# A change to a kernel

A Trainium2 kernel in raw Bass. Each change is traced through the code before it is run; then its result is given, and at the end why.

## The inputs

From the reference program:

~~~python
kernel_name = 'mk_xattn_seq_d1_seqx_r2_d3dc25'
_drawn_inputs = setup_inputs
def setup_inputs(seed: int=0):
    np.random.seed(seed)
    _w = jnp.asarray
    def _rec_inputs():
        import jax
        import jax.numpy as jnp
        _rk = jax.random.key(seed)
        x = -0.0003929 + 0.9999 * jax.random.normal(jax.random.fold_in(_rk, 1), (8, 512, 1024), jnp.float32)
        _lenS = 512 - jax.random.randint(jax.random.fold_in(_rk, 7), (8,), 0, max(1, 512 // 4) + 1, jnp.int32)
        _lenS2 = 512 - jax.random.randint(jax.random.fold_in(_rk, 8), (8,), 0, max(1, 512 // 4) + 1, jnp.int32)
        _ctx_2048P = jax.random.normal(jax.random.fold_in(_rk, 11), (8, 16, 1024), jnp.float32)
        _ctx_2048c = jax.random.dirichlet(jax.random.fold_in(_rk, 511), 0.3 * jnp.ones((16,), jnp.float32), (8, 512))
        _ctx_2048t = jnp.einsum('bsk,bkd->bsd', _ctx_2048c, _ctx_2048P)
        _ctx_2048t = _ctx_2048t * jax.lax.rsqrt(jnp.mean(jnp.square(_ctx_2048t)) + 1e-12) * 0.953939
        ctx_2048 = 2.81802e-05 + 1.00001 * (_ctx_2048t + 0.3 * jax.random.normal(jax.random.fold_in(_rk, 611), (8, 512, 1024), jnp.float32))
        return (x, ctx_2048)
    x, ctx_2048 = _rec_inputs()
    def _L0_xattn_setup():
        import jax, jax.numpy as jnp
        import numpy as np
        B, C1, C2, N = (8, 512, 512, 1024)
        D = C2 // 8
        key = jax.random.key(seed)
        ks = jax.random.split(key, 8)
        s1 = 1.0 / np.sqrt(C1)
        s2 = 1.0 / np.sqrt(C2)
        return {'x1': jax.random.normal(ks[0], (B, C1, N), jnp.float32), 'x2': jax.random.normal(ks[1], (B, C2, N), jnp.float32), 'Wq': jax.random.uniform(ks[2], (D, C1), jnp.float32, -s1, s1), 'bq': jax.random.uniform(ks[3], (D,), jnp.float32, -s1, s1), 'Wk': jax.random.uniform(ks[4], (D, C2), jnp.float32, -s2, s2), 'bk': jax.random.uniform(ks[5], (D,), jnp.float32, -s2, s2), 'Wv': jax.random.uniform(ks[6], (C1, C2), jnp.float32, -s2, s2), 'bv': jax.random.uniform(ks[7], (C1,), jnp.float32, -s2, s2)}
    _L0_xattn_all = _L0_xattn_setup()
    _L0_xattn_in = {k: v for k, v in _L0_xattn_all.items() if k in ('Wq', 'bq', 'Wk', 'bk', 'Wv', 'bv')}
    del _L0_xattn_all
    return {'x': x, 'ctx_2048': ctx_2048, 'L0_xattn_Wq': _L0_xattn_in['Wq'], 'L0_xattn_bq': _L0_xattn_in['bq'], 'L0_xattn_Wk': _L0_xattn_in['Wk'], 'L0_xattn_bk': _L0_xattn_in['bk'], 'L0_xattn_Wv': _L0_xattn_in['Wv'], 'L0_xattn_bv': _L0_xattn_in['bv']}
def setup_inputs(seed=0):
    import zlib
    import numpy as np
    out = dict(_drawn_inputs(seed))
    spreads = {}
    factors = {'L0_xattn_bq': 2.746, 'L0_xattn_bk': 8.0}
    for name, (base, spread) in spreads.items():
        noise = np.random.default_rng([zlib.crc32(name.encode()), seed]).standard_normal(out[name].shape)
        drawn = base * np.exp(spread * noise) if base else spread * noise
        out[name] = jnp.asarray(drawn.astype(out[name].dtype))
    for name, factor in factors.items():
        out[name] = (out[name] * factor).astype(out[name].dtype)
    return out
~~~

## The kernel

This version passes the check below.

~~~python
from contextlib import ExitStack
import concourse.bass as bass
from concourse import mybir
F32 = mybir.dt.float32
F32R = mybir.dt.float32r
ACT = mybir.ActivationFunctionType
ALU = mybir.AluOpType
AX_X = mybir.AxisListType.X
B, C, N, D = 8, 512, 1024, 64
P = 128
KT = C // P
CT = C // P
MT = N // P
HALVES = 2
NH = N // HALVES
NT = NH // P
ST = HALVES * NT
OG = HALVES * CT
ACC = MT + OG
BANKS = 4
OUTS = 4
Q = 32
NQ = P // Q
PAIRS = MT // 2
DVE_PAIRS = PAIRS // 2 + PAIRS
MOVED = NQ * NQ * 16
def build(nc, x1_d, x2_d, wq_d, bq_d, wk_d, bk_d, wv_d, bv_d, out_d):
    with ExitStack() as ctx:
        def sb(name, shape, dt):
            return ctx.enter_context(nc.sbuf_tensor(name, shape, dt))
        def psum(name, shape):
            return ctx.enter_context(nc.psum_tensor(name, shape, F32))
        def sem(name):
            return ctx.enter_context(nc.semaphore(name))
        stage = sb("stage", [P, KT, N], F32)
        xs_hi = sb("xs_hi", [P, KT, N], F32R)
        xs_lo = sb("xs_lo", [P, KT, N], F32R)
        vt_hi = sb("vt_hi", [P, MT, C], F32R)
        vt_lo = sb("vt_lo", [P, MT, C], F32R)
        probs = sb("probs", [P, 2, N], F32)
        blocks = sb("blocks", [P, N // Q, NT, Q], F32)
        pt_raw = sb("pt_raw", [P, MT, NH], F32)
        pt_hi = sb("pt_hi", [P, MT, NH], F32R)
        pt_lo = sb("pt_lo", [P, MT, NH], F32R)
        q_st = sb("q_st", [P, N], F32R)
        k_hh = sb("k_hh", [P, N], F32R)
        k_ll = sb("k_ll", [P, N], F32R)
        cross = sb("cross", [D, N], F32)
        full = sb("full", [D, N], F32)
        o_sb = sb("o_sb", [P, OUTS, NH], F32)
        wv_hi = sb("wv_hi", [P, KT, C], F32R)
        wv_lo = sb("wv_lo", [P, KT, C], F32R)
        wq_s = sb("wq_s", [P, KT, P], F32R)
        wk_s = sb("wk_s", [P, KT, P], F32R)
        ident = sb("ident", [P, P], F32)
        bias_q = sb("bias_q", [D, 1], F32)
        bias_k = sb("bias_k", [D, 1], F32)
        bias_v = sb("bias_v", [P, CT], F32)
        negmax = sb("negmax", [P, ST], F32)
        rowsum = sb("rowsum", [P, ST], F32)
        inv = sb("inv", [P, ST], F32)
        wv_raw = pt_raw[:, 0:KT, :]
        wq_raw = pt_raw[:, KT, 0:KT * D].rearrange("p (k d) -> p k d", d=D)
        wk_raw = pt_raw[:, KT, KT * D:2 * KT * D].rearrange("p (k d) -> p k d", d=D)
        x0_raw = blocks[:].rearrange("p (k a) t r -> p k (a t r)", k=KT)
        x0_hi = pt_hi[:].rearrange("p (k a) n -> p k (a n)", k=KT)
        x0_lo = pt_lo[:].rearrange("p (k a) n -> p k (a n)", k=KT)
        acc_ps = psum("acc_ps", [P, BANKS, NH])
        s_ps = psum("s_ps", [P, 2, 2, NH])
        s_wk = sem("s_wk")
        s_wq = sem("s_wq")
        s_bk = sem("s_bk")
        s_bqv = sem("s_bqv")
        s_wv = [sem(f"s_wv_{k}") for k in range(KT)]
        s_x0 = [sem(f"s_x0_{k}") for k in range(KT)]
        s_in = [sem(f"s_in_{k}") for k in range(KT)]
        s_res = [sem(f"s_res_{i}") for i in range(OUTS)]
        s_out = [sem(f"s_out_{i}") for i in range(OUTS)]
        s_moved = sem("s_moved")
        s_zero = sem("s_zero")
        s_ident = sem("s_ident")
        s_wkhi = sem("s_wkhi")
        s_wklo = sem("s_wklo")
        s_wqhi = sem("s_wqhi")
        s_wqlo = sem("s_wqlo")
        s_wvhi = sem("s_wvhi")
        s_wvlo = sem("s_wvlo")
        s_x1hi = sem("s_x1hi")
        s_x1lo_e = sem("s_x1lo_e")
        s_x1lo_o = sem("s_x1lo_o")
        s_x2hi = sem("s_x2hi")
        s_x2lo = sem("s_x2lo")
        s_x2lo_last = sem("s_x2lo_last")
        s_q = sem("s_q")
        s_k = sem("s_k")
        s_qcross = sem("s_qcross")
        s_kcross = sem("s_kcross")
        s_qsum = sem("s_qsum")
        s_ksum = sem("s_ksum")
        s_qhi = sem("s_qhi")
        s_qlo = sem("s_qlo")
        s_khi = sem("s_khi")
        s_klo = sem("s_klo")
        s_s = sem("s_s")
        s_max = sem("s_max")
        s_exp = sem("s_exp")
        s_inv = sem("s_inv")
        s_norm = sem("s_norm")
        s_blk = sem("s_blk")
        s_phi = sem("s_phi")
        s_plo = sem("s_plo")
        s_plo_odd = sem("s_plo_odd")
        s_used = sem("s_used")
        s_v = sem("s_v")
        s_vhi = sem("s_vhi")
        s_o = sem("s_o")
        s_acc = sem("s_acc")
        block = ctx.enter_context(nc.Block())
        def turned(t):
            return s_ps[:, t % 2, :, :].rearrange("p a (m r) -> p (a m) r", r=Q)
        def pt_tile(pt, t):
            return pt.rearrange("p m (i t r) -> p t (m i) r", i=NQ, t=NT)[:, t, :, :]
        def half_of(b, h):
            return b * HALVES + h
        @block.sync
        def _(sp):
            def load(src, b, k):
                sp.dma_start(stage[:, k, :], src[b, k * P:(k + 1) * P, :]).then_inc(s_in[k], 16)
            def residual(b, h, c):
                sp.dma_start(o_sb[:, c, :],
                             x1_d[b, c * P:(c + 1) * P, h * NH:(h + 1) * NH]).then_inc(s_res[c], 16)
            def next_residual(b, h, c):
                sp.wait_ge(s_out[c], half_of(b, h) * 16)
                residual(b, h, c)
            def store(b, h, c):
                sp.wait_ge(s_acc, b * ACC + BANKS + MT + h * CT + c + 1)
                sp.dma_start(out_d[b, c * P:(c + 1) * P, h * NH:(h + 1) * NH],
                             o_sb[:, c, :]).then_inc(s_out[c], 16)
            def move(b, h, quadrants=range(NQ)):
                if 0 in quadrants:
                    sp.wait_ge(s_blk, half_of(b, h) * NT + NT)
                for i in quadrants:
                    src = blocks[i * Q:(i + 1) * Q, :, :, :].rearrange("p (m j) t r -> p j m (t r)", j=NQ)
                    for j in range(NQ):
                        sp.dma_start(pt_raw[j * Q:(j + 1) * Q, :, i * P:(i + 1) * P],
                                     src[:, j, :, :]).then_inc(s_moved, 16)
            def next_x2(b, k):
                sp.wait_ge((s_x1lo_e, s_x1lo_o)[k % 2], b * 2 + k // 2 + 1)
                load(x2_d, b, k)
            def batch(b, last):
                nb = b + 1
                if not last:
                    for k in range(KT - 1):
                        sp.wait_ge(s_x2lo, b * (KT - 1) + k + 1)
                        load(x1_d, nb, k)
                    sp.wait_ge(s_x2lo_last, b + 1)
                    load(x1_d, nb, KT - 1)
                move(b, 1, range(0, 2))
                if not last:
                    next_x2(nb, 0)
                move(b, 1, range(2, NQ))
                if not last:
                    for k in range(1, KT):
                        next_x2(nb, k)
                store(b, 0, 0)
                store(b, 0, 1)
                next_residual(b, 1, 0)
                for c in (2, 3):
                    store(b, 0, c)
                    next_residual(b, 1, c - 1)
                store(b, 1, 0)
                next_residual(b, 1, 3)
                for c in range(1, CT):
                    store(b, 1, c)
                    if not last:
                        next_residual(nb, 0, c - 1)
                if not last:
                    move(nb, 0)
                    next_residual(nb, 0, CT - 1)
            for k in range(KT):
                load(x2_d, 0, k)
                if k == 0:
                    sp.dma_start(wk_raw, wk_d.rearrange("(k p) d -> p k d", p=P)).then_inc(s_wk, 16)
            for k in range(KT):
                sp.dma_start(wv_raw[:, k, :], wv_d[k * P:(k + 1) * P, :]).then_inc(s_wv[k], 16)
            sp.dma_start(wq_raw, wq_d.rearrange("(k p) d -> p k d", p=P)).then_inc(s_wq, 16)
            for k in range(KT):
                sp.dma_start(x0_raw[:, k, :], x1_d[0, k * P:(k + 1) * P, :]).then_inc(s_x0[k], 16)
                if k == 0:
                    sp.dma_start(bias_k[:], bk_d.rearrange("(d a) -> d a", a=1)).then_inc(s_bk, 16)
            sp.dma_start(bias_q[:], bq_d.rearrange("(d a) -> d a", a=1)).then_inc(s_bqv, 16)
            sp.dma_start(bias_v[:], bv_d.rearrange("(p c) -> p c", p=P)).then_inc(s_bqv, 16)
            for c in range(CT):
                residual(0, 0, c)
            with sp.Fori(0, B - 1) as b:
                batch(b, False)
            batch(B - 1, True)
            for i in range(OUTS):
                sp.wait_ge(s_out[i], 16 * B * HALVES)
        @block.gpsimd
        def _(pool):
            def low(out, src, hi):
                return nc.gpsimd.tensor_tensor(out, src, hi.bitcast(F32), ALU.subtract)
            nc.gpsimd.memset(ident[:], 0.0).then_inc(s_zero, 1)
            pool.wait_ge(s_zero, 1)
            nc.gpsimd.affine_select(out=ident[:], in_=ident[:], compare_op=ALU.not_equal, fill=1.0, base=0,
                                    pattern=[[-1, P]], channel_multiplier=1).then_inc(s_ident, 1)
            pool.wait_ge(s_wqhi, 1)
            low(wq_s[:, :, D:2 * D], wq_raw, wq_s[:, :, 0:D]).then_inc(s_wqlo, 1)
            for k in (0, 2):
                pool.wait_ge(s_x1hi, k + 1)
                low(x0_lo[:, k, :], x0_raw[:, k, :], x0_hi[:, k, :]).then_inc(s_x1lo_e, 1)
            def p_lo(b, j):
                pool.wait_ge(s_phi, half_of(b, 0) * PAIRS + j + 1)
                low(pt_lo[:, 2 * j:2 * j + 2, :], pt_raw[:, 2 * j:2 * j + 2, :],
                    pt_hi[:, 2 * j:2 * j + 2, :]).then_inc(s_plo_odd, 1)
            with pool.Fori(0, B - 1) as b:
                for k in (0, 2):
                    pool.wait_ge(s_x1hi, b * KT + KT + k + 1)
                    low(xs_lo[:, k, :], stage[:, k, :], xs_hi[:, k, :]).then_inc(s_x1lo_e, 1)
                for k in range(KT - 1):
                    pool.wait_ge(s_x2hi, b * KT + KT + k + 1)
                    low(xs_lo[:, k, :], stage[:, k, :], xs_hi[:, k, :]).then_inc(s_x2lo, 1)
                p_lo(b + 1, 1)
                p_lo(b + 1, 3)
        @block.scalar
        def _(act):
            def copy(out, in_):
                return nc.scalar.activation(out, in_, ACT.Copy)
            def round_x1(b, k):
                act.wait_ge(s_in[k], b * 32)
                copy(xs_hi[:, k, :], stage[:, k, :]).then_inc(s_x1hi, 1)
            def round_x2(b, k):
                act.wait_ge(s_in[k], b * 32 + 16)
                copy(xs_hi[:, k, :], stage[:, k, :]).then_inc(s_x2hi, 1)
            def cross_rows(slot):
                return copy(cross[:], s_ps[D:2 * D, slot, :, :].rearrange("p a n -> p (a n)"))
            def q_cross(b):
                act.wait_ge(s_q, b + 1)
                cross_rows(0).then_inc(s_qcross, 1)
            def q_high(b):
                act.wait_ge(s_qsum, b + 1)
                copy(q_st[0:D, :], full[:]).then_inc(s_qhi, 1)
            def k_cross(b):
                act.wait_ge(s_k, b + 1)
                cross_rows(1).then_inc(s_kcross, 1)
            def k_high(b):
                act.wait_ge(s_ksum, b + 1)
                for half in range(2):
                    copy(k_hh[half * D:(half + 1) * D, :], full[:]).then_inc(s_khi, 1)
            def exp(b, t, first=False):
                act.wait_ge(s_max, b * ST + t + 1)
                if not first:
                    act.wait_ge(s_blk, b * ST + t - 1)
                nc.scalar.activation(probs[:, t % 2, :], s_ps[:, t % 2, :, :].rearrange("p a n -> p (a n)"),
                                     ACT.Exp, bias=negmax[:, t:t + 1],
                                     accum_out=rowsum[:, t:t + 1]).then_inc(s_exp, 1)
            def v_hi(b, m):
                act.wait_ge(s_v, b * MT + m + 1)
                copy(vt_hi[:, m, :], acc_ps[:, m % BANKS, :]).then_inc(s_vhi, 1)
            def p_hi(b, h, j):
                if j == 0:
                    act.wait_ge(s_moved, half_of(b, h) * MOVED)
                if j < PAIRS - 1:
                    act.wait_ge(s_used, half_of(b, h) * (PAIRS - 1) - (PAIRS - 1) + j + 1)
                else:
                    act.wait_ge(s_o, half_of(b, h) * CT)
                copy(pt_hi[:, 2 * j:2 * j + 2, :], pt_raw[:, 2 * j:2 * j + 2, :]).then_inc(s_phi, 1)
            def v_phase(b):
                v_hi(b, 1)
                exp(b, 4)
                v_hi(b, 2)
                exp(b, 5)
                v_hi(b, 3)
                p_hi(b, 0, 0)
                p_hi(b, 0, 1)
                v_hi(b, 4)
                p_hi(b, 0, 2)
                p_hi(b, 0, 3)
                v_hi(b, 5)
                exp(b, 6)
                v_hi(b, 6)
                v_hi(b, 7)
            def batch(b, last):
                nb = b + 1
                if not last:
                    round_x1(nb, 0)
                    round_x1(nb, 1)
                exp(b, 7)
                if not last:
                    round_x1(nb, 2)
                    round_x1(nb, 3)
                    q_cross(nb)
                    round_x2(nb, 0)
                    q_high(nb)
                p_hi(b, 1, 0)
                if not last:
                    round_x2(nb, 1)
                p_hi(b, 1, 1)
                if not last:
                    round_x2(nb, 2)
                p_hi(b, 1, 2)
                p_hi(b, 1, 3)
                if not last:
                    round_x2(nb, 3)
                if last:
                    return
                k_cross(nb)
                k_high(nb)
                for t in range(NT):
                    exp(nb, t)
                v_hi(nb, 0)
                v_phase(nb)
            def first_p_hi(t):
                act.wait_ge(s_blk, t + 1)
                copy(pt_tile(pt_hi, t), turned(t)).then_inc(s_phi, 1)
            for k in range(KT):
                act.wait_ge(s_in[k], 16)
                copy(xs_hi[:, k, :], stage[:, k, :]).then_inc(s_x2hi, 1)
                if k == 0:
                    act.wait_ge(s_wk, 16)
                    copy(wk_s[:, :, 0:D], wk_raw).then_inc(s_wkhi, 1)
            for k in range(KT):
                act.wait_ge(s_wv[k], 16)
                copy(wv_hi[:, k, :], wv_raw[:, k, :]).then_inc(s_wvhi, 1)
            k_cross(0)
            act.wait_ge(s_wq, 16)
            copy(wq_s[:, :, 0:D], wq_raw).then_inc(s_wqhi, 1)
            for k in range(KT):
                if k == KT - 1:
                    v_hi(0, 0)
                act.wait_ge(s_x0[k], 16)
                copy(x0_hi[:, k, :], x0_raw[:, k, :]).then_inc(s_x1hi, 1)
            v_hi(0, 1)
            k_high(0)
            q_cross(0)
            v_hi(0, 2)
            q_high(0)
            v_hi(0, 3)
            exp(0, 0, first=True)
            exp(0, 1, first=True)
            v_hi(0, 4)
            first_p_hi(0)
            first_p_hi(1)
            v_hi(0, 5)
            exp(0, 2)
            exp(0, 3)
            v_hi(0, 6)
            first_p_hi(2)
            first_p_hi(3)
            exp(0, 4)
            v_hi(0, 7)
            exp(0, 5)
            exp(0, 6)
            with act.Fori(0, B - 1) as b:
                batch(b, False)
            batch(B - 1, True)
        @block.vector
        def _(dve):
            def sub(out, a, hi):
                return nc.vector.tensor_tensor(out, a, hi.bitcast(F32), ALU.subtract)
            def join(bias, slot):
                return nc.vector.scalar_tensor_tensor(
                    out=full[:], in0=s_ps[0:D, slot, :, :].rearrange("p a n -> p (a n)"), scalar=bias[:, 0:1],
                    in1=cross[:], op0=ALU.add, op1=ALU.add)
            def q_sum(b):
                dve.wait_ge(s_qcross, b + 1)
                join(bias_q, 0).then_inc(s_qsum, 1)
            def q_low(b):
                dve.wait_ge(s_qhi, b + 1)
                sub(q_st[D:2 * D, :], full[:], q_st[0:D, :]).then_inc(s_qlo, 1)
            def k_sum(b):
                dve.wait_ge(s_kcross, b + 1)
                join(bias_k, 1).then_inc(s_ksum, 1)
            def k_low(b):
                for half in range(2):
                    dve.wait_ge(s_khi, b * 2 + half + 1)
                    sub(k_ll[half * D:(half + 1) * D, :], full[:], k_hh[0:D, :]).then_inc(s_klo, 1)
            def low_x1(b, k):
                dve.wait_ge(s_x1hi, b * KT + k + 1)
                sub(xs_lo[:, k, :], stage[:, k, :], xs_hi[:, k, :]).then_inc(s_x1lo_o, 1)
            def low_x2(b, k):
                dve.wait_ge(s_x2hi, b * KT + k + 1)
                return sub(xs_lo[:, k, :], stage[:, k, :], xs_hi[:, k, :])
            def neg_max(b, t):
                dve.wait_ge(s_s, b * ST + t + 1)
                nc.vector.tensor_reduce(negmax[:, t:t + 1], s_ps[:, t % 2, :, :].rearrange("p a n -> p (a n)"),
                                        AX_X, ALU.max, negate=True).then_inc(s_max, 1)
            def normalise(b, t):
                dve.wait_ge(s_exp, b * ST + t + 1)
                nc.vector.reciprocal(inv[:, t:t + 1], rowsum[:, t:t + 1]).then_inc(s_inv, 1)
                dve.wait_ge(s_inv, b * ST + t + 1)
                nc.vector.tensor_scalar(probs[:, t % 2, :], probs[:, t % 2, :], inv[:, t:t + 1], None,
                                        ALU.mult).then_inc(s_norm, 1)
            def turn(b, t, first=False):
                h, i = t // NT, t % NT
                if i == 0 and not first:
                    dve.wait_ge(s_moved, half_of(b, h) * MOVED - MOVED)
                dve.wait_ge(s_norm, b * ST + t + 1)
                nc.vector.transpose(blocks[:, :, i, :],
                                    probs[:, t % 2, :].rearrange("p (j r) -> p j r", r=Q)).then_inc(s_blk, 1)
            def v_lo(b, m):
                dve.wait_ge(s_vhi, b * MT + m + 1)
                sub(vt_lo[:, m, :], acc_ps[:, m % BANKS, :], vt_hi[:, m, :]).then_inc(s_acc, 1)
            def p_lo(b, h, j):
                dve.wait_ge(s_phi, half_of(b, h) * PAIRS + j + 1)
                sub(pt_lo[:, 2 * j:2 * j + 2, :], pt_raw[:, 2 * j:2 * j + 2, :],
                    pt_hi[:, 2 * j:2 * j + 2, :]).then_inc(s_plo, 1)
            def out(b, h, c):
                dve.wait_ge(s_o, b * OG + h * CT + c + 1)
                dve.wait_ge(s_res[c], half_of(b, h) * 16 + 16)
                nc.vector.scalar_tensor_tensor(
                    out=o_sb[:, c, :], in0=acc_ps[:, c % BANKS, :], scalar=bias_v[:, c:c + 1],
                    in1=o_sb[:, c, :], op0=ALU.add, op1=ALU.add).then_inc(s_acc, 1)
            def v_phase(b):
                v_lo(b, 1)
                neg_max(b, 4)
                v_lo(b, 2)
                normalise(b, 4)
                neg_max(b, 5)
                v_lo(b, 3)
                normalise(b, 5)
                turn(b, 4)
                p_lo(b, 0, 0)
                v_lo(b, 4)
                neg_max(b, 6)
                p_lo(b, 0, 2)
                turn(b, 5)
                v_lo(b, 5)
                normalise(b, 6)
                v_lo(b, 6)
                neg_max(b, 7)
                turn(b, 6)
                v_lo(b, 7)
                normalise(b, 7)
            def batch(b, last):
                nb = b + 1
                dve.wait_ge(s_plo_odd, b * 2 + 2)
                turn(b, 7)
                if not last:
                    low_x1(nb, 1)
                    low_x1(nb, 3)
                out(b, 0, 0)
                out(b, 0, 1)
                if not last:
                    dve.wait_ge(s_klo, nb * 2)
                    q_sum(nb)
                    q_low(nb)
                out(b, 0, 2)
                for j in range(PAIRS - 1):
                    p_lo(b, 1, j)
                p_lo(b, 1, PAIRS - 1)
                if not last:
                    low_x2(nb, KT - 1).then_inc(s_x2lo_last, 1)
                out(b, 0, 3)
                out(b, 1, 0)
                if not last:
                    dve.wait_ge(s_qlo, nb + 1)
                    k_sum(nb)
                    k_low(nb)
                out(b, 1, 1)
                if last:
                    out(b, 1, 2)
                    out(b, 1, 3)
                    return
                neg_max(nb, 0)
                normalise(nb, 0)
                neg_max(nb, 1)
                turn(nb, 0)
                out(b, 1, 2)
                normalise(nb, 1)
                neg_max(nb, 2)
                turn(nb, 1)
                normalise(nb, 2)
                neg_max(nb, 3)
                turn(nb, 2)
                out(b, 1, 3)
                normalise(nb, 3)
                turn(nb, 3)
                v_lo(nb, 0)
                v_phase(nb)
            def first_p_lo(t):
                dve.wait_ge(s_phi, t + 1)
                sub(pt_tile(pt_lo, t), turned(t), pt_tile(pt_hi, t)).then_inc((s_plo, s_plo_odd)[t % 2], 1)
            nc.vector.memset(negmax[:], 0.0).then_inc(s_acc, BANKS)
            for k in range(KT):
                low_x2(0, k).then_inc(s_x2lo if k < KT - 1 else s_x2lo_last, 1)
                if k == 0:
                    dve.wait_ge(s_wkhi, 1)
                    sub(wk_s[:, :, D:2 * D], wk_raw, wk_s[:, :, 0:D]).then_inc(s_wklo, 1)
            for k in range(KT):
                dve.wait_ge(s_wvhi, k + 1)
                sub(wv_lo[:, k, :], wv_raw[:, k, :], wv_hi[:, k, :]).then_inc(s_wvlo, 1)
            dve.wait_ge(s_bk, 16)
            k_sum(0)
            for k in (1, 3):
                dve.wait_ge(s_x1hi, k + 1)
                sub(x0_lo[:, k, :], x0_raw[:, k, :], x0_hi[:, k, :]).then_inc(s_x1lo_o, 1)
                v_lo(0, k // 2)
            k_low(0)
            dve.wait_ge(s_bqv, 2 * 16)
            dve.wait_ge(s_klo, 2)
            q_sum(0)
            v_lo(0, 2)
            q_low(0)
            v_lo(0, 3)
            neg_max(0, 0)
            neg_max(0, 1)
            normalise(0, 0)
            normalise(0, 1)
            v_lo(0, 4)
            first_p_lo(0)
            first_p_lo(1)
            v_lo(0, 5)
            neg_max(0, 2)
            neg_max(0, 3)
            normalise(0, 2)
            normalise(0, 3)
            v_lo(0, 6)
            first_p_lo(2)
            first_p_lo(3)
            neg_max(0, 4)
            neg_max(0, 5)
            normalise(0, 4)
            v_lo(0, 7)
            dve.wait_ge(s_x1lo_e, 2)
            turn(0, 4, first=True)
            normalise(0, 5)
            neg_max(0, 6)
            turn(0, 5)
            neg_max(0, 7)
            normalise(0, 6)
            turn(0, 6)
            normalise(0, 7)
            with dve.Fori(0, B - 1) as b:
                batch(b, False)
            batch(B - 1, True)
        @block.tensor
        def _(pe):
            def project_tile(weights, hi, lo, slot, k, by_rows=False):
                for part, x in enumerate((hi, lo)):
                    for h in range(HALVES):
                        cols = x[:, k, h * NH:(h + 1) * NH]
                        if by_rows:
                            cols = cols.rearrange("p (i t r) -> p t i r", i=NQ, t=NT)
                        mm = nc.tensor.matmul(s_ps[:, slot, h, :], weights[:, k, :], cols,
                                              start=(k == 0 and part == 0), stop=(k == KT - 1 and part == 1))
                return mm
            def scores(t):
                rows = q_st[:, t * P:(t + 1) * P]
                for h in range(HALVES):
                    cols = slice(h * NH, (h + 1) * NH)
                    nc.tensor.matmul(s_ps[:, t % 2, h, :], rows, k_hh[:, cols], start=True, stop=False)
                    mm = nc.tensor.matmul(s_ps[:, t % 2, h, :], rows, k_ll[:, cols], start=False, stop=True)
                mm.then_inc(s_s, 1)
            def scores_first(b, t):
                if t == 0:
                    pe.wait_ge(s_qsum, b + 1)
                    pe.wait_ge(s_qlo, b + 1)
                    pe.wait_ge(s_klo, b * 2 + 2)
                else:
                    pe.wait_ge(s_ksum, b + 1)
                scores(t)
            def scores_next(b, t):
                pe.wait_ge(s_exp, b * ST + t - 1)
                scores(t)
            def v_tile(m, k):
                cols = slice(m * P, (m + 1) * P)
                for x, w in ((xs_hi, wv_hi), (xs_hi, wv_lo), (xs_lo, wv_hi)):
                    mm = nc.tensor.matmul(acc_ps[:, m % BANKS, :], x[:, k, cols], w[:, k, :],
                                          start=(k == 0 and w is wv_hi and x is xs_hi),
                                          stop=(k == KT - 1 and x is xs_lo))
                return mm
            def v_group(b, m, part=None):
                if part != 1:
                    pe.wait_ge(s_acc, b * ACC + m + 1)
                for k in range(KT // 2 if part == 1 else 0, KT // 2 if part == 0 else KT):
                    mm = v_tile(m, k)
                if part != 0:
                    mm.then_inc(s_v, 1)
            def out_part(b, h, c, m):
                if m == 0:
                    pe.wait_ge(s_acc, b * ACC + MT + h * CT + c + 1)
                if c == 0:
                    if h == 0:
                        pe.wait_ge(s_acc, b * ACC + BANKS + m + 1)
                    if m % 2 == 0:
                        j = m // 2
                        if h == 1:
                            pe.wait_ge(s_plo, b * DVE_PAIRS + PAIRS // 2 + j + 1)
                        elif j % 2 == 0:
                            pe.wait_ge(s_plo, b * DVE_PAIRS + j // 2 + 1)
                        else:
                            pe.wait_ge(s_plo_odd, b * 2 + j // 2 + 1)
                cols = slice(c * P, (c + 1) * P)
                for v, p in ((vt_hi, pt_hi), (vt_hi, pt_lo), (vt_lo, pt_hi)):
                    mm = nc.tensor.matmul(acc_ps[:, c % BANKS, :], v[:, m, cols], p[:, m, :],
                                          start=(m == 0 and v is vt_hi and p is pt_hi),
                                          stop=(m == MT - 1 and v is vt_lo))
                if m == MT - 1:
                    mm.then_inc(s_o, 1)
                elif c == CT - 1 and m % 2:
                    mm.then_inc(s_used, 1)
            def q_next(b):
                pe.wait_ge(s_exp, b * ST - 1)
                for k in range(KT):
                    pe.wait_ge((s_x1lo_e, s_x1lo_o)[k % 2], b * 2 + k // 2 + 1)
                    mm = project_tile(wq_s, xs_hi, xs_lo, 0, k, by_rows=True)
                mm.then_inc(s_q, 1)
            def k_next(b):
                pe.wait_ge(s_exp, b * ST)
                for k in range(KT):
                    if k < KT - 1:
                        pe.wait_ge(s_x2lo, b * (KT - 1) + k + 1)
                    else:
                        pe.wait_ge(s_x2lo_last, b + 1)
                    mm = project_tile(wk_s, xs_hi, xs_lo, 1, k)
                mm.then_inc(s_k, 1)
            def v_phase(b):
                for m in range(1, MT):
                    v_group(b, m)
                    if m in (1, 2, 4, 5):
                        scores_next(b, NT + (1, 2, 4, 5).index(m))
            def batch(b, last):
                nb = b + 1
                for c in range(CT):
                    for m in range(MT):
                        if (c, m) == (2, 0) and not last:
                            q_next(nb)
                        out_part(b, 0, c, m)
                for c in range(CT):
                    for m in range(MT):
                        if not last:
                            if (c, m) == (1, 0):
                                k_next(nb)
                            if (c, m) == (2, 3):
                                scores_first(nb, 0)
                            if (c, m) == (2, 6):
                                scores_first(nb, 1)
                            if (c, m) == (3, 1):
                                scores_next(nb, 2)
                            if (c, m) == (3, 5):
                                scores_next(nb, 3)
                        out_part(b, 1, c, m)
                if last:
                    return
                v_group(nb, 0)
                v_phase(nb)
            def first_turn(t):
                pe.wait_ge(s_norm, t + 1)
                for m in range(MT):
                    mm = nc.tensor.transpose(s_ps[:, t % 2, m // NT, (m % NT) * P:(m % NT + 1) * P],
                                             probs[:, t % 2, m * P:(m + 1) * P], ident[:])
                mm.then_inc(s_blk, 1)
            def first_scores(t):
                pe.wait_ge((s_plo, s_plo_odd)[t % 2], t // 2)
                scores(t)
            pe.wait_ge(s_wklo, 1)
            for k in range(KT):
                if k < KT - 1:
                    pe.wait_ge(s_x2lo, k + 1)
                else:
                    pe.wait_ge(s_x2lo_last, 1)
                mk = project_tile(wk_s, xs_hi, xs_lo, 1, k)
            mk.then_inc(s_k, 1)
            pe.wait_ge(s_acc, 1)
            for k in range(KT):
                pe.wait_ge(s_wvlo, k + 1)
                mv = v_tile(0, k)
            mv.then_inc(s_v, 1)
            v_group(0, 1)
            pe.wait_ge(s_wqlo, 1)
            for k in range(KT):
                if k == 2:
                    v_group(0, 2, part=0)
                pe.wait_ge((s_x1lo_e, s_x1lo_o)[k % 2], k // 2 + 1)
                mq = project_tile(wq_s, x0_hi, x0_lo, 0, k, by_rows=True)
            mq.then_inc(s_q, 1)
            v_group(0, 2, part=1)
            v_group(0, 3)
            v_group(0, 4, part=0)
            scores_first(0, 0)
            scores_first(0, 1)
            v_group(0, 4, part=1)
            v_group(0, 5, part=0)
            pe.wait_ge(s_ident, 1)
            first_turn(0)
            first_turn(1)
            v_group(0, 5, part=1)
            first_scores(2)
            first_scores(3)
            v_group(0, 6)
            first_turn(2)
            first_turn(3)
            v_group(0, 7, part=0)
            first_scores(4)
            first_scores(5)
            v_group(0, 7, part=1)
            scores_next(0, 6)
            scores_next(0, 7)
            with pe.Fori(0, B - 1) as b:
                batch(b, False)
            batch(B - 1, True)
_INS = ["x", "ctx_2048", "L0_xattn_Wq", "L0_xattn_bq", "L0_xattn_Wk", "L0_xattn_bk", "L0_xattn_Wv", "L0_xattn_bv"]
def kernel(**inputs):
    import numpy as _np
    import concourse.bacc as _bacc
    from concourse import mybir as _mybir
    from concourse.bass_utils import run_bass_kernel_spmd as _run
    nc = _bacc.Bacc("TRN2", target_bir_lowering=False, num_devices=1)
    arrays, args = {}, []
    for name in _INS:
        a = _np.asarray(inputs[name])
        if a.ndim == 2:
            a = a.T
        if name == "L0_xattn_bv":
            a = a.reshape(CT, P).T.reshape(C)
        a = _np.ascontiguousarray(a)
        arrays[f"in_{name}_dram"] = a
        args.append(nc.dram_tensor(f"in_{name}_dram", a.shape, _mybir.dt.from_np(a.dtype), kind="ExternalInput").ap())
    out = nc.dram_tensor("out_dram", (B, C, N), F32, kind="ExternalOutput").ap()
    build(nc, *args, out)
    r = _run(nc, [arrays], core_ids=[0])
    return r.results[0]["out_dram"]
~~~

## The check

Each version is built for the chip and then run in the instruction-level simulator with its race detector on. The run must end, and the outputs must be finite and agree with the reference within bounds. A version can fail by a data race, a semaphore race, a deadlock, NaN or inf, wrong values, a read of memory that it has not written, or a refusal by the build. The simulator fills memory that was never written with NaN and refuses most reads of bytes that still belong to an earlier tile.

## Change 1, to the kernel above

~~~diff
--- before.py
+++ after.py
@@ -44,7 +44,8 @@
         pt_lo = sb("pt_lo", [P, MT, NH], F32R)
         q_st = sb("q_st", [P, N], F32R)
         k_hh = sb("k_hh", [P, N], F32R)
-        k_ll = sb("k_ll", [P, N], F32R)
+        q_dup = sb("q_dup", [P, N], F32R)
+        k_lo = sb("k_lo", [P, NH], F32R)
         cross = sb("cross", [D, N], F32)
         full = sb("full", [D, N], F32)
         o_sb = sb("o_sb", [P, OUTS, NH], F32)
@@ -241,6 +242,7 @@
             def q_high(b):
                 act.wait_ge(s_qsum, b + 1)
                 copy(q_st[0:D, :], full[:]).then_inc(s_qhi, 1)
+                copy(q_dup[D:2 * D, :], full[:]).then_inc(s_qhi, 1)
             def k_cross(b):
                 act.wait_ge(s_k, b + 1)
                 cross_rows(1).then_inc(s_kcross, 1)
@@ -367,15 +369,16 @@
                 dve.wait_ge(s_qcross, b + 1)
                 join(bias_q, 0).then_inc(s_qsum, 1)
             def q_low(b):
-                dve.wait_ge(s_qhi, b + 1)
+                dve.wait_ge(s_qhi, b * 2 + 1)
                 sub(q_st[D:2 * D, :], full[:], q_st[0:D, :]).then_inc(s_qlo, 1)
             def k_sum(b):
                 dve.wait_ge(s_kcross, b + 1)
                 join(bias_k, 1).then_inc(s_ksum, 1)
             def k_low(b):
-                for half in range(2):
-                    dve.wait_ge(s_khi, b * 2 + half + 1)
-                    sub(k_ll[half * D:(half + 1) * D, :], full[:], k_hh[0:D, :]).then_inc(s_klo, 1)
+                dve.wait_ge(s_khi, b * 2 + 1)
+                for h in range(HALVES):
+                    cols = slice(h * NH, (h + 1) * NH)
+                    sub(k_lo[h * D:(h + 1) * D, :], full[:, cols], k_hh[0:D, cols]).then_inc(s_klo, 1)
             def low_x1(b, k):
                 dve.wait_ge(s_x1hi, b * KT + k + 1)
                 sub(xs_lo[:, k, :], stage[:, k, :], xs_hi[:, k, :]).then_inc(s_x1lo_o, 1)
@@ -547,16 +550,19 @@
                                               start=(k == 0 and part == 0), stop=(k == KT - 1 and part == 1))
                 return mm
             def scores(t):
-                rows = q_st[:, t * P:(t + 1) * P]
+                rows = slice(t * P, (t + 1) * P)
                 for h in range(HALVES):
-                    cols = slice(h * NH, (h + 1) * NH)
-                    nc.tensor.matmul(s_ps[:, t % 2, h, :], rows, k_hh[:, cols], start=True, stop=False)
-                    mm = nc.tensor.matmul(s_ps[:, t % 2, h, :], rows, k_ll[:, cols], start=False, stop=True)
+                    nc.tensor.matmul(s_ps[:, t % 2, h, :], q_st[:, rows], k_hh[:, h * NH:(h + 1) * NH],
+                                     start=True, stop=False)
+                for h, q_hi in enumerate((q_st[0:D, rows], q_dup[D:2 * D, rows])):
+                    mm = nc.tensor.matmul(s_ps[:, t % 2, h, :], q_hi, k_lo[h * D:(h + 1) * D, :],
+                                          start=False, stop=True)
                 mm.then_inc(s_s, 1)
             def scores_first(b, t):
                 if t == 0:
                     pe.wait_ge(s_qsum, b + 1)
                     pe.wait_ge(s_qlo, b + 1)
+                    pe.wait_ge(s_qhi, b * 2 + 2)
                     pe.wait_ge(s_klo, b * 2 + 2)
                 else:
                     pe.wait_ge(s_ksum, b + 1)
~~~

### Trace

1. The diff, hunk by hunk.
- Allocation: `k_ll` [128, 1024] goes, and `q_dup` [128, 1024] and `k_lo` [128, 512] come, all F32R.
- `q_high`: a second ACT copy from `full` into `q_dup[D:2 * D, :]`, so `s_qhi` rises by 2 per batch.
- `q_low`: its wait becomes `b * 2 + 1`.
- `k_low`: one wait, `s_khi` at `b * 2 + 1`, in place of two. Two subs fill `k_lo` rows 0-63 (columns 0-511) and rows 64-127 (columns 512-1023), each raising `s_klo`.
- `scores`: two full-array matmuls with `k_hh`, then two with K=64 on partitions 0-63 and 64-127.
- `scores_first`: adds a wait on `s_qhi` at `b * 2 + 2`.

2. Space, in bytes per partition. `stage`, `xs_hi`, `xs_lo`, `vt_hi`, `vt_lo`, `blocks`, `pt_raw`, `pt_hi` and `pt_lo` are nine at 16384, giving 147456. `probs`, `o_sb`, `wv_hi` and `wv_lo` add 32768, giving 180224. `q_st`, `k_hh`, `q_dup`, `cross` and `full` add 20480, giving 200704. `k_lo` adds 2048, `wq_s` and `wk_s` 4096, `ident` 512 and the small tensors about 120. The total is 207480. The Trainium skill's page on SBUF gives about 208 KiB usable, which is 212992. It fits with about 5.5 KB to spare.

3. Do the new scores compute the right product? For h=0, `q_st` times `k_hh` gives (q_hi + q_lo)·k_hi. Then `q_st[0:D]` times `k_lo[0:64]` adds q_hi·k_lo for columns 0-511. For h=1, `q_dup[64:128]` times `k_lo[64:128]` adds the same for columns 512-1023. Only q_lo·k_lo is missing, a product of two rounding remainders, so the numbers stay close.

4. Accumulation groups and operands. Slot `t % 2` with h=0 and h=1 covers two separate 2 KiB banks. Both starts come first and both stops later, but `start=True` on h=1 clears only its own bank, so group h=0 keeps its bits. The K=64 pairs start at matching partitions, 0 with 0 and 64 with 64. The two row tiles write different banks, which avoids the row-tile collision. The subs read `full` and `k_hh` both from partition 0, so their inputs share a quadrant.

5. Who uses `s_qhi`? ACT alone increments it: values 1 and 2 in batch 0, 3 and 4 in batch 1. `q_low(1)` waits for 3, which is the `q_st[0:D]` copy. `scores_first(1, 0)` waits for 4, which is the `q_dup` copy. ACT is a strict FIFO, so the counts name the intended copies.

6. Can `full` be overwritten while the second `q_high` copy reads it? In the loop, the next writer is `k_sum(nb)`, which waits on `s_kcross`. ACT issues `k_cross(nb)` after both `q_high(nb)` copies, and DVE waits for its completion. In the other direction, `q_sum(nb)` waits on `s_qcross`, raised by an ACT copy after `k_high(b)`. That ordering holds.

7. Can `q_dup` or `k_lo` be rewritten while old scores still read them? `q_high(nb)` follows `s_qsum`, then `s_qcross`, then `s_q`, which PE raises in `q_next(nb)` after every `scores` of batch b. `k_low(nb)` follows `s_k`, raised by `k_next(nb)`, also later on PE. Both are closed.

8. What did the removed second wait in `k_low` order? `k_high(b)` runs
`for half in range(2): copy(k_hh[half * D:(half + 1) * D, :], full[:]).then_inc(s_khi, 1)`.
Half 0 makes `s_khi` 2b+1 and half 1 makes it 2b+2. Formerly DVE waited for 2b+2 before its second `s_klo` increment, so PE's wait on `s_klo` at 2b+2 also covered rows 64-127 of `k_hh`. Now `k_low` waits only for 2b+1, and both `s_klo` increments can come while the half-1 copy still runs. PE never waits on `s_khi` itself. Does some other wait cover it?

9. Batch 0. The ACT order is `k_high(0)`, `q_cross(0)`, `v_hi(0, 2)`, `q_high(0)`. PE's `scores_first(0, 0)` waits for `s_qhi >= 2`, and that copy is behind both `k_hh` copies on the FIFO. `s_qsum` comes through `s_qcross`, also behind them. The upper half is covered here.

10. First loop trip, b=0, nb=1. The ACT order is `q_cross(1)`, `round_x2(1, 0)`, `q_high(1)`, the `p_hi(0, 1, j)` copies mixed with `round_x2`, `k_cross(1)`, `k_high(1)`, then `exp(1, 0)`. Here `q_high` comes before `k_high`, the reverse of batch 0. `s_qhi >= 4` is met before `k_high(1)` is issued and says nothing about `k_hh`.

11. The other waits of `scores_first(1, 0)`: `s_qsum >= 2` and `s_qlo >= 2` precede `k_sum(1)` on DVE. `s_klo >= 4` needs `s_khi >= 3`, which is the half-0 copy only. PE reaches this point at `(c, m) == (2, 3)` of h=1. The last `s_acc` wait there is `0 + 8 + 4 + 2 + 1 = 15`, which is 4 + 8 + 3 and so reaches `out(0, 0, 2)`, before `k_low(1)` on DVE. The `s_plo` waits at c=0 are older still. ACT's next signal after half 1 is `exp(1, 0)`, which itself waits on the scores through `s_max`.

12. So `nc.tensor.matmul(s_ps[:, t % 2, h, :], q_st[:, rows], k_hh[:, ...])` reads all 128 partitions of `k_hh`, and nothing orders that read after ACT's write to rows 64-127. Timing gives no guarantee: the ACT copy of 1024 elements takes about a microsecond, and the two 512-element subs overlap it. Trips nb=2 to 7 have the same shape, for example nb=4 with `s_khi` at 9 against the needed 10. `scores_first(1, 1)` waits only on `s_ksum`, which closes nothing either.

13. A hang? Every new threshold, `2b+1` and `2b+2` on `s_qhi` and `2b+1` on `s_khi`, is reached by increments that do not depend on its waiter. None is found.

14. Weighing. Space, operands, arithmetic, `s_qhi` counts and the reuse of `full` hold. The one fault is the lost ordering between ACT's half-1 copy into `k_hh[64:128]` and PE's first scores of every batch after batch 0. The address is not fresh memory, since it holds the previous batch's keys, so no NaN precedes it. The forecast is that the race detector reports it first, with stale values only a possible consequence.

Verdict before the run: it fails with a data race (chance of passing: 4 in 100).

### Result

The version failed with a data race.

~~~text
RaceCondition: Single-core race (core 0)
READ(k_hh) without proper synchronization with prior op WRITE(k_hh) which is Activation instruction #58, but this READ is only synchronized with Activation instructions through #57.
Prior Instruction I-510 : ACT Activation out=[dt.float32r@k_hh_set+65536:[[1024, 64], [1, 1024]]] in=[dt.float32@full_set:[[1024, 64], [1, 1024]], 0, 1, 0] func=ActivationFunctionType.Copy  update:S[s_khi]++1
Current Instruction I-1510 :  PE Matmult wait:S[s_klo]>=R[PE_tmp_1335] out=[dt.float32@s_ps_set:[[2048, 128], [1, 512]]] in=[dt.float32r@k_hh_set:[[1024, 128], [1, 512]], dt.float32r@q_st_set:[[1024, 128], [1, 128]]] start_tensor_calc=True stop_tensor_calc=False tile_size=(128, 128) tile_position=(0, 0) 
~~~

## Trying a fix

Steps 8 and 10 to 12 found this: I-510 writes `k_hh` from element 65536, row 64, as Activation #58; I-1510 reads all 128 rows, synchronized through #57. A repair must order PE after that copy; waiting in `scores_first` keeps the early `k_low`.

~~~diff
--- before.py
+++ after.py
@@ -565,4 +565,5 @@
                     pe.wait_ge(s_qhi, b * 2 + 2)
                     pe.wait_ge(s_klo, b * 2 + 2)
+                    pe.wait_ge(s_khi, b * 2 + 2)
                 else:
                     pe.wait_ge(s_ksum, b + 1)
~~~

`s_khi` reaches `b * 2 + 2` only when the half-1 copy completes, so every row of `k_hh` is ordered before PE's first scores, and later scores follow on PE. The copy depends on `s_ksum`, not on these scores, so no cycle appears. The next `s_khi` increments come after `s_k` from a later `k_next`, so they cannot race the wait. The remaining risk is a fault later in the loop, perhaps in the 64-row matmuls, which looks small. Chance of passing: 93 in 100.

The patched version passed the check.

The run confirms for the simulator that `pe.wait_ge(s_khi, b * 2 + 2)` cures the race; the patched version was not run on a chip. All of the change stays, `k_low`'s single wait included, and that wait still lets its second sub overlap the half-1 copy. PE may not start the first scores during that copy. In batch 0 the wait only repeats order that step 9 found. `k_low` is another place: waiting there for each half's count in turn would carry the order through `s_klo`.

## Why change 1 failed

The rule is from the code and the message: a completion count does not cover an instruction that its engine issues after the counted ones, and of ACT's work PE inherits through `s_klo` only what DVE had waited for. In the passing kernel `dve.wait_ge(s_khi, b * 2 + half + 1)` carried the ordering. A chip is exposed too: engines synchronise only through semaphores, as the Trainium skill's architecture page says, so the first scores may use the previous batch's upper `k_hh` rows. How often is not run.

The trace in hindsight. The forecast before the first run was right, and by the right cause. Step 8 found the lost ordering; steps 10 and 11 decided it. One remark in step 11 is false if it is read as DVE order: the `s_plo` waits at c=0 come earlier on PE, but the `p_lo(0, 1, j)` signals they need come after `out(0, 0, 2)` on DVE, not before it. They still precede `k_low(1)`, so the conclusion stands. The counts recompute: 207480 bytes, `s_acc` 15 = 4 + 8 + 3, `s_khi` 9 against 10 for nb=4. The pass of the patched version settles, for the simulator, the K=64 matmuls, the space and the dropped q_lo·k_lo term. It also bears out steps 6 and 7, since the patch adds no wait on DVE or ACT and leaves the reuse of `full`, `q_dup` and `k_lo` as the change had it.

To carry over. When a change weakens a wait because its own instruction needs less data, check which later engine relied on that wait through the next semaphore. Test any substitute wait in the steady loop order as well as in the prologue.
